# Start-up preamble on all compute engines: tiled matmuls into PSUM, PSUM reads by Vector and Scalar, and a new GpSimd block writing the input buffers

A Trainium2 kernel in raw Bass, reviewed for correctness before it was run.

## The reference

~~~python
import numpy as np
import jax
import jax.numpy as jnp
def _softmax(x, axis=-1):
    return jax.nn.softmax(x, axis=axis)
def _gelu(x):
    return jax.nn.gelu(x, approximate=True)
def _silu(x):
    return jax.nn.silu(x)
def _sigmoid(x):
    return jax.nn.sigmoid(x)
def _layernorm(x, axis=-1, eps=1e-05):
    m = jnp.mean(x, axis=axis, keepdims=True)
    v = jnp.var(x, axis=axis, keepdims=True)
    return (x - m) / jnp.sqrt(v + eps)
def _scatter_add(tgt, idx, src, axis=0):
    return tgt.at[idx].add(src)
def _segment_sum(src, seg, n):
    return jax.ops.segment_sum(src, seg, n)
kernel_name = 'mk_vit_tower_cls_d1_tok_img256_r4_d1f86f'
def setup_inputs(seed: int=0):
    np.random.seed(seed)
    _w = jnp.asarray
    def _rec_inputs():
        import jax
        import jax.numpy as jnp
        _rk = jax.random.key(seed)
        x = -0.000928989 + 1.00043 * jax.random.normal(jax.random.fold_in(_rk, 1), (64, 64, 64, 1), jnp.float32)
        cls_tok = 0.02 * jax.random.normal(jax.random.fold_in(_rk, 5), (1, 1, 64), jnp.float32)
        return (x, cls_tok)
    x, cls_tok = _rec_inputs()
    def _L0_tok_setup():
        import jax, jax.numpy as jnp
        import numpy as np
        L = 4
        M1 = 12
        M2 = 12
        BN_EPS = 1e-05
        def _fourier_layer(v, W1, W2):
            B, C, Sx, Sy = v.shape
            x_ft = jnp.fft.rfft2(v)
            out1 = jnp.einsum('bixy,ioxy->boxy', x_ft[:, :, :M1, :M2], W1)
            out2 = jnp.einsum('bixy,ioxy->boxy', x_ft[:, :, -M1:, :M2], W2)
            out_ft = jnp.zeros((B, C, Sx, Sy // 2 + 1), jnp.complex64)
            out_ft = out_ft.at[:, :, :M1, :M2].set(out1)
            out_ft = out_ft.at[:, :, Sx - M1:, :M2].set(out2)
            return jnp.fft.irfft2(out_ft, s=(Sx, Sy))
        key = jax.random.key(seed)
        ks = jax.random.split(key, 10)
        B, S, d_a, d_v, d_u = (16, 64, 3, 32, 1)
        return {'x': jax.random.normal(ks[0], (B, S, S, 1), jnp.float32), 'p_w': jax.random.normal(ks[1], (d_a, d_v), jnp.float32) * 0.3, 'p_b': jax.random.normal(ks[2], (d_v,), jnp.float32) * 0.1, 'fw1': jax.random.normal(ks[3], (L, d_v, d_v, M1, M2, 2), jnp.float32) * (1.0 / d_v), 'fw2': jax.random.normal(ks[4], (L, d_v, d_v, M1, M2, 2), jnp.float32) * (1.0 / d_v), 'w_w': jax.random.normal(ks[5], (L, d_v, d_v), jnp.float32) * (1.0 / np.sqrt(d_v)), 'w_b': jax.random.normal(ks[6], (L, d_v), jnp.float32) * 0.1, 'bn_g': jnp.ones((L, d_v), jnp.float32), 'bn_b': jnp.zeros((L, d_v), jnp.float32), 'q_w': jax.random.normal(ks[7], (d_v, d_u), jnp.float32) * 0.3, 'q_b': jax.random.normal(ks[8], (d_u,), jnp.float32) * 0.1}
    _L0_tok_all = _L0_tok_setup()
    _L0_tok_in = {k: v for k, v in _L0_tok_all.items() if k in ('p_w', 'p_b', 'fw1', 'fw2', 'w_w', 'w_b', 'bn_g', 'bn_b', 'q_w', 'q_b')}
    del _L0_tok_all
    def _L0_attn_setup():
        import jax, jax.numpy as jnp
        import numpy as np
        HEADS = 8
        EPS = 1e-05
        def _ln(t, w, b, headc):
            m = jnp.mean(t, axis=-1, keepdims=True)
            d = t - m
            std = jnp.sqrt(jnp.sum(d * d, axis=-1, keepdims=True) / (headc - 1))
            return w * (d / (std + EPS)) + b
        key = jax.random.key(seed)
        B, N, C = (32, 1024, 64)
        headc = C // HEADS
        x = jax.random.normal(key, (B, N, C), dtype=jnp.float32)
        return {'x': x, 'kln_weight': jnp.ones((HEADS, 1, headc), dtype=jnp.float32), 'kln_bias': jnp.zeros((HEADS, 1, headc), dtype=jnp.float32), 'vln_weight': jnp.ones((HEADS, 1, headc), dtype=jnp.float32), 'vln_bias': jnp.zeros((HEADS, 1, headc), dtype=jnp.float32)}
    _L0_attn_all = _L0_attn_setup()
    _L0_attn_in = {k: v for k, v in _L0_attn_all.items() if k in ('kln_weight', 'kln_bias', 'vln_weight', 'vln_bias')}
    del _L0_attn_all
    def _L0_ffn_setup():
        import jax, jax.numpy as jnp
        import numpy as np
        NUM_EXPERTS = 8
        TOP_K = 2
        B, S, D = (8, 2048, 64)
        def _moe(tokens, router_w, w1, b1, w2, b2):
            N = tokens.shape[0]
            E = router_w.shape[0]
            logits = tokens.astype(jnp.float32) @ router_w.astype(jnp.float32).T
            probs = jax.nn.softmax(logits, axis=-1)
            rw, re = jax.lax.top_k(probs, TOP_K)
            if TOP_K > 1:
                rw = rw / jnp.maximum(rw.sum(-1, keepdims=True), 1e-12)
            rw = rw.astype(tokens.dtype)
            combine = jnp.zeros((N, E), tokens.dtype).at[jnp.arange(N)[:, None], re].set(rw)
            out = tokens
            for e in range(E):
                h = jax.nn.gelu(tokens @ w1[e] + b1[e], approximate=False)
                y = h @ w2[e] + b2[e]
                out = out + combine[:, e:e + 1] * y
            return out
        key = jax.random.key(seed)
        ks = jax.random.split(key, 4)
        scale = 1.0 / np.sqrt(D).astype(np.float32)
        return {'input_embeddings': jax.random.normal(ks[0], (B, S, D), jnp.float32), 'router_w': jax.random.normal(ks[1], (NUM_EXPERTS, D), jnp.float32) * scale, 'w1': jax.random.normal(ks[2], (NUM_EXPERTS, D, D), jnp.float32) * scale, 'b1': jnp.zeros((NUM_EXPERTS, D), jnp.float32), 'w2': jax.random.normal(ks[3], (NUM_EXPERTS, D, D), jnp.float32) * scale, 'b2': jnp.zeros((NUM_EXPERTS, D), jnp.float32)}
    _L0_ffn_all = _L0_ffn_setup()
    _L0_ffn_in = {k: v for k, v in _L0_ffn_all.items() if k in ('router_w', 'w1', 'b1', 'w2', 'b2')}
    del _L0_ffn_all
    return {'x': x, 'cls_tok': cls_tok, 'L0_tok_p_w': _L0_tok_in['p_w'], 'L0_tok_p_b': _L0_tok_in['p_b'], 'L0_tok_fw1': _L0_tok_in['fw1'], 'L0_tok_fw2': _L0_tok_in['fw2'], 'L0_tok_w_w': _L0_tok_in['w_w'], 'L0_tok_w_b': _L0_tok_in['w_b'], 'L0_tok_bn_g': _L0_tok_in['bn_g'], 'L0_tok_bn_b': _L0_tok_in['bn_b'], 'L0_tok_q_w': _L0_tok_in['q_w'], 'L0_tok_q_b': _L0_tok_in['q_b'], 'L0_attn_kln_weight': _L0_attn_in['kln_weight'], 'L0_attn_kln_bias': _L0_attn_in['kln_bias'], 'L0_attn_vln_weight': _L0_attn_in['vln_weight'], 'L0_attn_vln_bias': _L0_attn_in['vln_bias'], 'L0_ffn_router_w': _L0_ffn_in['router_w'], 'L0_ffn_w1': _L0_ffn_in['w1'], 'L0_ffn_b1': _L0_ffn_in['b1'], 'L0_ffn_w2': _L0_ffn_in['w2'], 'L0_ffn_b2': _L0_ffn_in['b2']}
def reference(x, cls_tok, L0_tok_p_w, L0_tok_p_b, L0_tok_fw1, L0_tok_fw2, L0_tok_w_w, L0_tok_w_b, L0_tok_bn_g, L0_tok_bn_b, L0_tok_q_w, L0_tok_q_b, L0_attn_kln_weight, L0_attn_kln_bias, L0_attn_vln_weight, L0_attn_vln_bias, L0_ffn_router_w, L0_ffn_w1, L0_ffn_b1, L0_ffn_w2, L0_ffn_b2):
    import jax
    import jax.numpy as jnp
    def _L0_tok_ref(x, p_w, p_b, fw1, fw2, w_w, w_b, bn_g, bn_b, q_w, q_b):
        import jax, jax.numpy as jnp
        import numpy as np
        L = 4
        M1 = 12
        M2 = 12
        BN_EPS = 1e-05
        def _fourier_layer(v, W1, W2):
            B, C, Sx, Sy = v.shape
            x_ft = jnp.fft.rfft2(v)
            out1 = jnp.einsum('bixy,ioxy->boxy', x_ft[:, :, :M1, :M2], W1)
            out2 = jnp.einsum('bixy,ioxy->boxy', x_ft[:, :, -M1:, :M2], W2)
            out_ft = jnp.zeros((B, C, Sx, Sy // 2 + 1), jnp.complex64)
            out_ft = out_ft.at[:, :, :M1, :M2].set(out1)
            out_ft = out_ft.at[:, :, Sx - M1:, :M2].set(out2)
            return jnp.fft.irfft2(out_ft, s=(Sx, Sy))
        B, Sx, Sy, _ = x.shape
        gx = jnp.broadcast_to(jnp.linspace(0.0, 1.0, Sx, dtype=jnp.float32)[None, :, None, None], (B, Sx, Sy, 1))
        gy = jnp.broadcast_to(jnp.linspace(0.0, 1.0, Sy, dtype=jnp.float32)[None, None, :, None], (B, Sx, Sy, 1))
        h = jnp.concatenate([x, gx, gy], axis=-1)
        v = h @ p_w + p_b
        v = jnp.transpose(v, (0, 3, 1, 2))
        for i in range(L):
            W1 = fw1[i, ..., 0] + 1j * fw1[i, ..., 1]
            W2 = fw2[i, ..., 0] + 1j * fw2[i, ..., 1]
            x1 = _fourier_layer(v, W1, W2)
            x2 = jnp.einsum('bcxy,cd->bdxy', v, w_w[i]) + w_b[i][None, :, None, None]
            v = x1 + x2
            mean = jnp.mean(v, axis=(0, 2, 3), keepdims=True)
            var = jnp.var(v, axis=(0, 2, 3), keepdims=True)
            v = (v - mean) * jax.lax.rsqrt(var + BN_EPS)
            v = v * bn_g[i][None, :, None, None] + bn_b[i][None, :, None, None]
            if i < L - 1:
                v = jax.nn.relu(v)
        out = jnp.einsum('bcxy,cu->bxyu', v, q_w) + q_b
        return jnp.squeeze(out)
    def _L0_attn_ref(x, kln_weight, kln_bias, vln_weight, vln_bias):
        import jax, jax.numpy as jnp
        import numpy as np
        HEADS = 8
        EPS = 1e-05
        def _ln(t, w, b, headc):
            m = jnp.mean(t, axis=-1, keepdims=True)
            d = t - m
            std = jnp.sqrt(jnp.sum(d * d, axis=-1, keepdims=True) / (headc - 1))
            return w * (d / (std + EPS)) + b
        B, N, C = x.shape
        headc = C // HEADS
        qkv = x.reshape(B, N, HEADS, headc).transpose(0, 2, 1, 3)
        k = _ln(qkv, kln_weight, kln_bias, headc)
        v = _ln(qkv, vln_weight, vln_bias, headc)
        kv = jnp.einsum('bhnd,bhne->bhde', k, v) / N
        out = jnp.einsum('bhnd,bhde->bhne', qkv, kv)
        out = out.transpose(0, 2, 1, 3).reshape(B, N, C)
        return out + x
    def _L0_ffn_ref(input_embeddings, router_w, w1, b1, w2, b2):
        import jax, jax.numpy as jnp
        import numpy as np
        NUM_EXPERTS = 8
        TOP_K = 2
        B, S, D = (8, 2048, 64)
        def _moe(tokens, router_w, w1, b1, w2, b2):
            N = tokens.shape[0]
            E = router_w.shape[0]
            logits = tokens.astype(jnp.float32) @ router_w.astype(jnp.float32).T
            probs = jax.nn.softmax(logits, axis=-1)
            rw, re = jax.lax.top_k(probs, TOP_K)
            if TOP_K > 1:
                rw = rw / jnp.maximum(rw.sum(-1, keepdims=True), 1e-12)
            rw = rw.astype(tokens.dtype)
            combine = jnp.zeros((N, E), tokens.dtype).at[jnp.arange(N)[:, None], re].set(rw)
            out = tokens
            for e in range(E):
                h = jax.nn.gelu(tokens @ w1[e] + b1[e], approximate=False)
                y = h @ w2[e] + b2[e]
                out = out + combine[:, e:e + 1] * y
            return out
        b, s, d = input_embeddings.shape
        tokens = input_embeddings.reshape(b * s, d)
        return _moe(tokens, router_w, w1, b1, w2, b2).reshape(b, s, d)
    h = _L0_tok_ref(x, L0_tok_p_w, L0_tok_p_b, L0_tok_fw1, L0_tok_fw2, L0_tok_w_w, L0_tok_w_b, L0_tok_bn_g, L0_tok_bn_b, L0_tok_q_w, L0_tok_q_b)
    h = jnp.concatenate([jnp.broadcast_to(cls_tok, (h.shape[0], 1, h.shape[2])), h], axis=1)
    h = h + _L0_attn_ref(_layernorm(h, axis=-1), L0_attn_kln_weight, L0_attn_kln_bias, L0_attn_vln_weight, L0_attn_vln_bias)
    h = h + _L0_ffn_ref(_layernorm(h, axis=-1), L0_ffn_router_w, L0_ffn_w1, L0_ffn_b1, L0_ffn_w2, L0_ffn_b2)
    return h
_drawn_inputs = setup_inputs
def setup_inputs(seed=0):
    import zlib
    import numpy as np
    out = dict(_drawn_inputs(seed))
    spreads = {'L0_tok_bn_g': (1.0, 0.2),
     'L0_tok_bn_b': (0.0, 0.1),
     'L0_attn_kln_weight': (1.0, 0.2),
     'L0_attn_kln_bias': (0.0, 0.424),
     'L0_attn_vln_weight': (1.0, 0.2),
     'L0_attn_vln_bias': (0.0, 0.378),
     'L0_ffn_b1': (0.0, 0.715),
     'L0_ffn_b2': (0.0, 0.496)}
    factors = {'L0_tok_p_b': 8.0, 'L0_tok_w_b': 8.0}
    for name, (base, spread) in spreads.items():
        noise = np.random.default_rng([zlib.crc32(name.encode()), seed]).standard_normal(out[name].shape)
        drawn = base * np.exp(spread * noise) if base else spread * noise
        out[name] = jnp.asarray(drawn.astype(out[name].dtype))
    for name, factor in factors.items():
        out[name] = (out[name] * factor).astype(out[name].dtype)
    return out
~~~

## The kernel before

This version passed the check below.

Parts that the change does not touch are left out, as marked.

~~~python
import numpy as np
import concourse.bass as bass
from concourse import mybir
from contextlib import ExitStack
BATCH, SIDE, CHANNELS, LAYERS = 64, 64, 32, 4
KX_HALF, KY = 12, 12
KX = 2 * KX_HALF
POSITIONS = SIDE * SIDE
QUAD = 4
QUADS = BATCH // QUAD
PAIRS = QUADS // 2
FEATURE_ROWS = 3
BN_EPS = 1e-5
HEADS, HEAD_DIM = 8, 8
DIM = HEADS * HEAD_DIM
EXPERTS = 8
TOKENS = SIDE + 1
LN_EPS = 1e-5
SLOTS = BATCH // 2 + 1
def transform_tables():
    kx = np.concatenate([np.arange(KX_HALF), np.arange(SIDE - KX_HALF, SIDE)]).astype(np.float64)
    ky = np.arange(KY, dtype=np.float64)
# ... lines 23 to 32 left out
    fx[0, :, 1], fx[1, :, 1] = -np.sin(ang), np.cos(ang)
    order = (np.arange(4)[:, None] + 4 * np.arange(16)[None, :]).reshape(-1)
    ang = 2 * np.pi * np.outer(kx, pos[order]) / SIDE
    ix = np.zeros((2, KX, 2, SIDE))
# ... lines 37 to 41 left out
    ang = 2 * np.pi * np.outer(ky, pos) / SIDE
    weight = np.where(ky == 0, 1.0, 2.0)[:, None] / SIDE
    iy = np.zeros((4, KY, 2, 4, SIDE))
    for x in range(4):
# ... lines 46 to 49 left out
def shape_tables():
    line = np.linspace(0.0, 1.0, SIDE, dtype=np.float32)
    grids = np.ones((FEATURE_ROWS, SIDE, SIDE), np.float32)
    grids[0] = line[:, None]
    grids[1] = line[None, :]
    p = np.arange(128)
    ident = np.eye(128, dtype=np.float32)
    average = (p[:, None] % 32 == p[None, :] % 32).astype(np.float32) / QUAD
    image_of = (p[:, None] // 32 == np.arange(32)[None, :]).astype(np.float32)
    split_rows = ((p[:, None] % 64 == np.arange(32)[None, :])).astype(np.float32)
    head = np.arange(64) // HEAD_DIM
    heads = (head[:, None] == head[None, :]).astype(np.float32) / np.float32(TOKENS)
    heads = np.concatenate([heads, heads])
    picks = np.tile(np.repeat(np.eye(EXPERTS, dtype=np.float32), 64, axis=1), (3, 1))
    falling = np.tile(np.arange(EXPERTS, 0, -1, dtype=np.float32), (128, 1))
    return (grids.reshape(FEATURE_ROWS, POSITIONS),
            np.ascontiguousarray(np.concatenate([ident, average, image_of, heads, falling, split_rows], axis=1)), picks)
def tower_kernel(nc, images, p_rows, p_cols, mode_w, conv_w, layer_cols, q_cols, cls_tok, head_rows,
                 router_t, w1_t, b1_cols, w2_rows, b2_rows, fy_d, fx_d, ix_d, iy_d, grids_d, masks_d, picks_d, out):
    fp32 = mybir.dt.float32
    ALU = mybir.AluOpType
    ACT = mybir.ActivationFunctionType
    AX = mybir.AxisListType
    raw_d = nc.dram_tensor("raw_maps", [LAYERS, QUADS, 128, POSITIONS], fp32, kind="Internal").ap()
    mixed_d = nc.dram_tensor("mixed_modes", [2 * KX, KY // 2, CHANNELS, 2 * BATCH], fp32, kind="Internal").ap()
    half_d = nc.dram_tensor("half_inverse", [KY * 2, 4, 16, BATCH * CHANNELS], fp32, kind="Internal").ap()
    tok_d = nc.dram_tensor("token_maps", [BATCH, 8, 512], fp32, kind="Internal").ap()
    ctx = ExitStack()
    with ctx:
        def sem(name):
            return ctx.enter_context(nc.semaphore(name))
# ... lines 81 to 83 left out
        MODES = KX * KY * BATCH
        with nc.sbuf_tensor("inputs", [128, 2 * POSITIONS], fp32) as inputs:
            pass
        inputs_r = ctx.enter_context(nc.sbuf_tensor("inputs_r", [128, 2 * POSITIONS], fp32r))
        with nc.sbuf_tensor("modes_region", [128, MODES], fp32) as modes_region:
            pass
        MODES_R = 4 * 2048 + 2 * 1024 + 4 * 128 + 2 * 256
        modes_r = ctx.enter_context(nc.sbuf_tensor("modes_r", [128, MODES_R], fp32r))
        ctx.enter_context(nc.sbuf_tensor("rest_of_modes", [128, MODES - MODES_R], fp32))
        AT_ARENA = 2 * POSITIONS + MODES
        arena = ctx.enter_context(nc.sbuf_tensor("arena", [128, 53032 - AT_ARENA], fp32))
        ps = ctx.enter_context(nc.psum_tensor("ps", [128, 8, 512], fp32))
# ... lines 96 to 112 left out
        at_half = take(2 * 2048)
        vin = [view(at_in + s * POSITIONS, POSITIONS) for s in range(2)]
        vmap = [view(at_map + s * POSITIONS, POSITIONS) for s in range(2)]
        modes = view(at_modes, KX * KY * BATCH).rearrange("p (y x b) -> p y x b", y=KY, x=KX)
# ... lines 117 to 140 left out
        fx = view(take(48), 48)
        ix = view(take(256), 256)
        iy = view(take(256), 256)
        masks = view(take(128 + 128 + 32 + 64 + 8 + 32), 392)
        ident, average, image_of = masks[:, 0:128], masks[:, 128:256], masks[:, 256:288]
        head_mask, falling, split_rows = masks[:, 288:352], masks[:, 352:360], masks[:, 360:392]
        wbd = view(take(128), 128)
        lcols = view(take(3), 3)
        qcols = view(take(2), 2)
        p0 = view(take(32), 32)
        prow = view(take(32), 32)
        pcol = view(take(4), 4)
        prt = view(take(128), 128)
        p0c = view(take(32), 32)
        prc = view(take(32), 32)
        estage = [view(take(128), 128) for _ in range(2)]
        mv = view(take(2), 2)
        tiny = view(take(8), 8)
        sc, sh = view(take(1), 1), view(take(1), 1)
        proj = view(take(32), 32)
        qbias = view(take(1), 1)
        eps_col = view(take(1), 1)
        hrow = [view(at_img + s * 1024, 1024) for s in range(2)]
        tables_in = sem("tables_in")
        zeroed = sem("zeroed")
        grids_in = sem("grids_in")
        layer_in = sem("layer_in")
        t_ready = sem("t_ready")
        t_prod = sem("t_prod")
        e_copied = sems("e_copied")
        f_in = sems("f_in")
        f_high, f_low = sem("f_high"), sem("f_low")
        t_split = sem("t_split")
        r_copied = sems("r_copied")
        g_high, g_low = sem("g_high"), sem("g_low")
        ld = [sems("ld_a"), sems("ld_b")]
        relu_done = sem("relu_done")
        transposed = sem("transposed")
        dft_full = sem("dft_full")
        part_a, part_v = sem("part_a"), sem("part_v")
        xs_full = sem("xs_full")
        modes_a, modes_v = sem("modes_a"), sem("modes_v")
        w_in = sems("w_in", 4)
        signed = sem("signed")
        mix_full = sems("mix_full")
        mix_ev = sems("mix_ev")
        mix_st = sems("mix_st")
        kx_in = sems("kx_in")
        ix_full = sems("ix_full")
# ... lines 190 to 206 left out
        COLS = SLOTS * DIM
        MAPS = (BATCH // 2) * DIM
        TCOLS = SLOTS * 128
# ... lines 210 to 261 left out
        J_CT = J_UP + 12
        J_OUT = J_CT + 3
        SPREAD = tuple((c, min(1024, TCOLS - c)) for c in range(0, TCOLS, 1024))
        PROJECTED = [QUADS - 2, QUADS - 1, *range(QUADS - 2)]
        GROUPS = ((14, 2), (0, 4), (4, 4), (8, 4), (12, 2))
        ENDS = (2, 6, 10, 14, 16)
        NORMED = ((BATCH // 2, 1), *((2 * a, 2 * n) for a, n in GROUPS))
        PARTS = ((0, 2048), (2048, 2048), (4096, 128))
# ... lines 270 to 275 left out
        def sync_constants(sp):
            sp.dma_start(as_slots(h0)[:, BATCH // 2, :], cls_tok.broadcast_to([128, DIM])).then_inc(tok_in, 16)
            sp.dma_start(hrows.rearrange("p (a d) -> p a d", a=4),
                         head_rows.unsqueeze(0).broadcast_to([128, 4, DIM])).then_inc(tok_in, 16)
            for i in range(2):
                rows = slice(64 * i, 64 * i + 64)
# ... lines 282 to 307 left out
        def first_root(act, i):
# ... lines 309 to 311 left out
            if which == 0:
                nc.scalar.activation(s3[:, sl], s2[:, sl], ACT.Sqrt, bias=eps_col, scale=1.0 / DIM)\
                    .then_inc(ln_root, 1)
            else:
                nc.scalar.activation(g3[:, hd], g2[:, hd], ACT.Sqrt, bias=0.0, scale=1.0 / (HEAD_DIM - 1))\
                    .then_inc(ln_root, 1)
        def scalar_tokens(act):
# ... lines 319 to 322 left out
            def last_root(i, a, n):
                act.wait_ge(ln_sum, 2 * len(NORMED) + 1 + i)
                nc.scalar.activation(s3[:, a:a + n], s2[:, a:a + n], ACT.Sqrt, bias=eps_col, scale=1.0 / DIM)\
                    .then_inc(ln_root, 1)
            for k, (at, n) in zip((J_N1T, J_N1T2, J_N1C), PARTS):
# ... lines 328 to 349 left out
        def tensor_tokens(pe):
# ... lines 351 to 354 left out
            def turn(k, tiles, source, rows):
                begin(k)
                for i, t in enumerate(tiles):
                    last = nc.tensor.transpose(cols(k, rows, 2048)[:, 128 * i:128 * i + 128], source[:, t, :],
                                               ident)
                last.then_inc(job_full[k % 2], 1)
# ... lines 361 to 371 left out
            nc.tensor.matmul(cols(J_KVC, low, 64), k3[low, BATCH // 2, :], v3[low, BATCH // 2, :], start=True,
                             stop=True).then_inc(job_full[J_KVC % 2], 1)
            for e, k in ((0, J_KV), (1, J_KV2)):
                begin(k)
# ... lines 376 to 479 left out
        def vector_first_norms(dve, link, a, n, k):
# ... lines 481 to 491 left out
            link(nc.vector.tensor_tensor(as_slots(n1)[:, sl, :], d3, wide(s4), ALU.mult))
            nc.vector.tensor_tensor(hsum[:, at], h0[:, at], n1[:, at], ALU.add).then_inc(n1_ready, 1)
            n3, d3, q3 = (as_heads(t)[:, hd, :] for t in (n1, dev, sq))
            wide = lambda t: t[:, hd].unsqueeze(2).broadcast_to([128, n * HEADS, HEAD_DIM])
# ... lines 496 to 514 left out
        def vector_chain(dve, links):
# ... lines 516 to 542 left out
            def last_norm(i, a, n):
# ... lines 544 to 552 left out
                link(nc.vector.reciprocal(s4[:, a:a + n], s3[:, a:a + n]))
                nc.vector.tensor_tensor(as_slots(n2)[:, a:a + n, :], d3, wide(s4), ALU.mult).then_inc(n2_ready, 1)
            def attended(k, at):
                wait_full(dve, k)
# ... lines 557 to 566 left out
            nc.vector.tensor_tensor(h1[0:BATCH, MAPS:COLS], hsum[0:BATCH, MAPS:COLS], ps[0:64, bank(J_CLST), 0:64],
                                    ALU.add).then_inc(job_ev[J_CLST % 2], 1)
            wait_evacuated(dve, J_CLST)
            last_norm(2, 32, 1)
# ... lines 571 to 617 left out
            nc.vector.tensor_copy(pick[0:24], picks[0:24]).then_inc(split_ready, 1)
            nc.vector.tensor_tensor(hsum, h1, n2, ALU.add).then_inc(n2_ready, 1)
            for i in (0, 2):
                k, (at, n) = J_CT + i, PARTS[i]
# ... lines 622 to 657 left out
        MIX_ORDER = [("mix", 0), ("mix", 1)]
# ... lines 659 to 661 left out
        RING = KY // 2
        AHEAD = 4
        @block.sync
        def _(sp):
            for s in from_one:
                sp.sem_inc(s, 1)
            for dst, src in ((img[0:BATCH, :], images), (fy.rearrange("p h n -> p (h n)"), fy_d), (fx, fx_d),
                             (ix[0:96, :], ix_d), (iy[0:96, :], iy_d), (masks, masks_d), (qcols, q_cols),
                             (pcol[0:32, :], p_cols), (p0, p_rows[0:1, :].broadcast_to([128, 32]))):
                sp.dma_start(dst, src).then_inc(tables_in, 16)
            sp.wait_ge(zeroed, 4)
            for row in (BATCH, 96):
# ... lines 674 to 688 left out
            HEAD = 4 * QUAD * CHANNELS
# ... lines 690 to 739 left out
            def input_load(l, q, s, h):
                sp.dma_start(half(vin[s], h), raw_half(l - 1, q, h)).then_inc(ld[s][h], 16)
            def output_pass(l, first):
                sp.wait_ge(ix_st[0], 16 * RING * (l + 1))
# ... lines 744 to 778 left out
                with sp.Fori(0, PAIRS - 1) as it:
                    steps(it, True)
                steps(PAIRS - 1, False)
            def spectrum_pass(l):
# ... lines 783 to 798 left out
            def features(u):
                for row in (0, 64):
                    sp.dma_start(img[row:row + 32, :], images[32 * u:32 * u + 32, :]).then_inc(f_in[u], 16)
            layer_tables(0)
            sp.wait_ge(transposed, 2)
# ... lines 804 to 807 left out
            mix(0)
            output_pass(0, True)
            with sp.Fori(1, LAYERS) as l:
                spectrum_pass(l)
# ... lines 812 to 832 left out
            sync_tokens(sp)
        @block.scalar
        def _(act):
            def part_evac(l, q, s, c, halves=(0, 1)):
# ... lines 837 to 856 left out
            def relu(p, it, s, h):
                act.wait_ge(ld[s][h], 16 * (input_use(p, it) + 1))
                nc.scalar.activation(half(vin[s], h), half(vin[s], h), ACT.Relu, bias=sh, scale=sc)\
                    .then_inc(relu_done, 1)
            def mix(l):
                for what, n in MIX_ORDER:
                    if what == "mix":
                        s, i = n % 2, RING * l + n // 2
                        act.wait_ge(mix_full[s], i + 1)
                        if s == 0:
                            act.wait_ge(mix_st[n // 2 % 2], 64 * (RING // 2 * l + n // 4))
                        nc.scalar.copy(mixed[n // 2 % 2][:, s],
                                       ps[:, 2 * s:2 * s + 2, 0:384].rearrange("p h (k b) -> p h k b", b=BATCH))\
                            .then_inc(mix_ev[s], 1)
                    else:
                        for ky in (2 * n, 2 * n + 1):
                            act.wait_ge(ix_full[0], KY * l + ky + 1)
                            act.wait_ge(ix_st[ky % 2], 16 * (RING * l + n))
                            nc.scalar.copy(xhalf[ky % 2].rearrange("p (b o) -> p b o", o=CHANNELS)[:, :, 0:16],
                                           ps[:, 4:6, :].rearrange("p h (b o) -> p (h b) o", o=16))\
                                .then_inc(ix_ev[0], 1)
            def map_evac(l, it, s, h):
                act.wait_ge(out_full[h], QUADS * l + 2 * it + s + 1)
                if h == 0:
                    act.wait_ge(map_st[s], past(32 * (PAIRS * l + it)))
                    act.wait_ge(stat_done[s], past(PAIRS * l + it))
                nc.scalar.copy(half(vmap[s], h).rearrange("p (b n) -> p b n", b=4), ps[:, 4 * h:4 * h + 4, :])\
                    .then_inc(out_ev[h], 1)
            def norm_root(l):
                act.wait_ge(bn_p, 2 * l + 2)
                nc.scalar.activation(tiny[:, 3:4], ps[:, 1, 0:1], ACT.Sqrt, bias=eps_col).then_inc(bn_s, 1)
            act.wait_ge(zeroed, 5)
            part_evac(0, 0, 0, 0)
            act.wait_ge(xs_full, past(1))
            nc.scalar.copy(spect[:, 0:288], ps[:, 4, 0:288]).then_inc(modes_a, 1)
            def features_high(u):
                act.wait_ge(f_in[u], 48 if u == 0 else 32)
                nc.scalar.copy(feats[u], img).then_inc(f_high, 1)
            features_high(0)
            with act.Fori(0, PAIRS) as it:
                for s in range(2):
                    modes_evac(2 * it + s, s, x_step(0, 2 * it + s))
            mix(0)
            act.wait_ge(mix_ev[1], RING)
            nc.scalar.copy(exphigh, expconv).then_inc(t_split, 1)
            nc.scalar.copy(iyhigh[0:96], iy[0:96]).then_inc(t_split, 1)
            def g_part(it, s):
                act.wait_ge(g_in[s], 64 * (it + 1))
                q = 2 * it + s
                if not isinstance(q, int) or q >= 2:
                    act.wait_ge(out_full[1], q - 1)
                nc.scalar.copy(ghigh[s][0:96], gtile[s][0:96]).then_inc(g_high, 1)
            def first_output(it, more=True):
                for s in range(2):
                    if more or s == 0:
                        g_part(it + s, 1 - s)
# ... lines 913 to 922 left out
            with act.Fori(1, LAYERS) as l:
# ... lines 924 to 942 left out
                with act.Fori(0, PAIRS - 2) as it:
                    for s in range(2):
                        spectrum(l, it, s, True)
                for q in range(QUADS - 4, QUADS):
                    spectrum(l, q // 2, q % 2, q + 3 < QUADS)
# ... lines 948 to 957 left out
                with act.Fori(0, PAIRS - 1) as it:
                    output(l, it, False)
                output(l, PAIRS - 1, True)
                norm_root(l)
            act.wait_ge(bn_v, 3 * LAYERS + 2)
# ... lines 963 to 975 left out
            scalar_tokens(act)
        @block.tensor
        def _(pe):
            def y_transform(l, q, s, c):
                pe.wait_ge(transposed, 2 * c + 2)
                blocks = vmap[s].rearrange("p (h d m) -> p h d m", h=2, d=16)
                for h in range(2):
# ... lines 983 to 985 left out
                    for d in range(8 * h, 8 * h + 8):
                        for yh in range(2):
                            last = nc.tensor.matmul(ps[:, d // 4, 96 * (d % 4):96 * (d % 4) + 96],
                                                    blocks[:, yh, d], fy[:, yh, :], start=(yh == 0), stop=(yh == 1))
                    last.then_inc(dft_full, 1)
            def x_transform(l, q, s, c, x):
# ... lines 992 to 996 left out
                for ky in range(KY):
                    last = nc.tensor.matmul(ps[:, 4 + 2 * s + ky // 6, 48 * (ky % 6):48 * (ky % 6) + 48],
                                            part[s][:, 4 * ky:4 * ky + 4, :].rearrange("p j c -> p (j c)"), fx,
                                            start=True, stop=True)
                last.then_inc(xs_full, 1)
            def mix(l):
                pe.wait_ge(modes_a, past(x_step(l, QUADS)))
                pe.wait_ge(modes_v, past(x_step(l, QUADS)))
                for what, n in MIX_ORDER:
                    if what == "mix":
# ... lines 1007 to 1010 left out
                        for k in range(KX_HALF):
                            for m in range(2):
                                last = nc.tensor.matmul(
                                    ps[64 * m:64 * m + 64, 2 * s + k // 6, 64 * (k % 6):64 * (k % 6) + 64],
                                    wring[n % AHEAD][0:64, KX_HALF * m + k, :], modes[0:64, n, KX_HALF * m + k, :],
                                    start=True, stop=True)
                        last.then_inc(mix_full[s], 1)
                    else:
                        pe.wait_ge(kx_in[n % 2], 32 * (RING // 2 * l + n // 2 + 1))
                        rows = kxin[n % 2][0:96].rearrange("k (o e b) -> k e b o", e=2, b=BATCH)
                        for e in range(2):
                            for h in range(2):
                                pe.wait_ge(ix_ev[h], KY * l + 2 * n + e)
                                for g in range(2):
                                    last = nc.tensor.matmul(ps[:, 4 + 2 * h + g, :], ix[0:96, 128 * h:128 * h + 128],
                                                            rows[:, e, 32 * g:32 * g + 32, :], start=True, stop=True)
                                last.then_inc(ix_full[h], 1)
            def map_out(l, it, s, stationary, source, ready):
                for h in range(2):
                    ready(h)
                    pe.wait_ge(out_ev[h], past(QUADS * l + 2 * it + s))
                    for i in range(2):
                        if h:
                            pe.wait_ge(ix_ev[i], KY * (l + 1))
                        else:
                            pe.wait_ge(mix_ev[i], RING * (l + 1))
                    for n in range(4 * h, 4 * h + 4):
                        nc.tensor.matmul(ps[:, n, :], stationary, source[:, 512 * n:512 * n + 512],
                                         start=True, stop=False)
                    if h == 0:
                        pe.wait_ge(g_in[s], 64 * (PAIRS * l + it + 1))
                    for n in range(4 * h, 4 * h + 4):
                        for g in range(2):
                            last = nc.tensor.matmul(ps[:, n, 256 * g:256 * g + 256], gtile[s][0:96, 2 * n + g, :],
                                                    iy[0:96, :], start=False, stop=(g == 1))
                    last.then_inc(out_full[h], 1)
            def norm_sums(l):
                for h in range(2):
                    pe.wait_ge(out_ev[h], past(QUADS * (l + 1)))
                for k in range(2):
                    pe.wait_ge(bn_v, 3 * l + 1 + k)
                    nc.tensor.matmul(ps[:, k, 0:1], average, (mv if k == 0 else tiny)[:, 0:1], start=True, stop=True)\
                        .then_inc(bn_p, 1)
            pe.wait_ge(tables_in, 16 * 9)
            y_transform(0, 0, 0, 0)
            x_transform(0, 0, 0, 0, 0)
            pe.wait_ge(layer_in, 80)
            pe.wait_ge(t_ready, 2)
            nc.tensor.matmul(ps[:, 0, 0:32], pcol[0:32, 0:1].broadcast_to([32, 128]), wbd[0:32, 0:32],
                             start=True, stop=True)
            nc.tensor.matmul(ps[:, 1, 0:32], prt[0:32, :], wbd[0:32, 0:32], start=True, stop=True)\
                .then_inc(t_prod, 1)
            pe.wait_ge(modes_a, past(1))
            pe.wait_ge(modes_v, past(1))
            with pe.Fori(0, PAIRS) as it:
                for s in range(2):
                    pe.wait_ge(e_copied[s], it + 1)
                    pe.wait_ge(modes_a, past(2 * it + s))
                    pe.wait_ge(modes_v, past(2 * it + s))
                    for h in range(2):
                        last = nc.tensor.matmul(ps[:, 4 + 2 * s + h, 0:288], estage[s], spect[:, 288 * h:288 * h + 288],
                                                start=True, stop=True)
                    last.then_inc(xs_full, 1)
            mix(0)
            def first_output(it, u):
                for s in range(2):
                    q = 2 * it + s
                    pe.wait_ge(r_copied[s], it + 1)
                    pe.wait_ge(g_low, q + 1)
                    for h in range(2):
                        pe.wait_ge(out_ev[h], past(q))
                        for i in range(2):
                            for n in range(4 * h, 4 * h + 4):
                                nc.tensor.matmul(ps[:, n, :], rstage[s][i], feats[u][:, 512 * n:512 * n + 512],
                                                 start=(i == 0), stop=False)
                        for n in range(4 * h, 4 * h + 4):
                            for g in range(2):
                                dst = ps[:, n, 256 * g:256 * g + 256]
                                tile = 2 * n + g
                                nc.tensor.matmul(dst, ghigh[s][0:96, tile, :], iyhigh[0:96], start=False, stop=False)
                                nc.tensor.matmul(dst, ghigh[s][0:96, tile, :], iylow[0:96], start=False, stop=False)
                                last = nc.tensor.matmul(dst, glow[s][0:96, tile, :], iyhigh[0:96], start=False,
                                                        stop=(g == 1))
                        last.then_inc(out_full[h], 1)
# ... lines 1095 to 1105 left out
            with pe.Fori(1, LAYERS) as l:
# ... lines 1107 to 1118 left out
                with pe.Fori(0, PAIRS) as it:
                    for s in range(2):
                        halves = 2 * (QUADS * (2 * l - 1) + 2 * it + s)
                        map_out(l, it, s, wbd, vin[s], lambda h: pe.wait_ge(relu_done, halves + h + 1))
                norm_sums(l)
            pe.wait_ge(bn_v, 3 * LAYERS + 1)
            nc.tensor.matmul(ps[:, 7, 0:1], tiny[:, 6:7].broadcast_to([128, 128]), tiny[:, 7:8], start=True, stop=True)\
                .then_inc(bn_p, 1)
            def project(source, it, s, h):
                if h == 0:
                    pe.wait_ge(proj_ev[s], past(it))
                for n in range(4):
                    last = nc.tensor.matmul(ps[32 * n:32 * n + 32, 2 * s + h, :], proj,
                                            half(source, h)[:, 512 * n:512 * n + 512], start=True, stop=True)
                if h:
                    last.then_inc(proj_full[s], 1)
            for s in range(2):
                for h in range(2):
                    project(vmap[s], 0, s, h)
            with pe.Fori(1, PAIRS) as it:
                for s in range(2):
                    for h in range(2):
                        pe.wait_ge(ld[s][h], 16 * input_use(2 * LAYERS - 2, it))
                        project(vin[s], it, s, h)
            tensor_tokens(pe)
        @block.vector
        def _(dve):
            links = [0]
            def link(ins):
                links[0] += 1
                ins.then_inc(vchain, 1)
                dve.wait_ge(vchain, links[0])
            def part_evac(l, q, s, c, halves=(0, 1)):
                for h in halves:
                    dve.wait_ge(dft_full, past(2 * c + h + 1))
                    if h == 0 and not isinstance(c, int):
                        dve.wait_ge(xs_full, past(x_step(l, q) - 1))
                    for ri in range(2):
                        src = ps[64:128, 2 * h:2 * h + 2, 0:384].rearrange("p b (c n) -> p n b c", c=4)
                        last = nc.vector.tensor_copy(
                            part[s][64 * ri:64 * ri + 64, :, 16 * h + 1:16 * h + 16:2]
                            .rearrange("p k (b c) -> p k b c", c=4), src[:, 48 * ri:48 * ri + 48])
                    last.then_inc(part_v, 1)
            def modes_evac(q, s, c):
                dve.wait_ge(xs_full, past(c + 1))
                for j in range(2, 4):
                    for ri in range(2):
                        src = ps[32 * j:32 * j + 32, 4 + 2 * s:6 + 2 * s, 0:288]\
                            .rearrange("p h (y r x) -> p h y r x", y=6, r=2)[:, :, :, ri, :]
                        dst = modes[32 * ri:32 * ri + 32, :, :, bass.ds(QUAD * q + j, 1)]\
# ... lines 1169 to 1175 left out
            def block_transpose(l, q, s, c, h):
# ... lines 1177 to 1179 left out
                xs = slice(32 * h, 32 * h + 32)
                nc.vector.transpose(y_rows(vmap[s])[:, xs], x_y(vin[s])[:, xs]).then_inc(transposed, 1)
            def mix(l):
                def sign(ky):
                    w = wring[ky % AHEAD][32:64, :, 0:32]
                    dve.wait_ge(w_in[ky % AHEAD], 16 * (KY // AHEAD * l + ky // AHEAD + 1))
                    nc.vector.tensor_scalar(w, w, -1.0, None, ALU.mult).then_inc(signed, 1)
                for ky in range(AHEAD - 1):
                    sign(ky)
# ... lines 1189 to 1208 left out
            def norm(l):
                for s in range(2):
                    dve.wait_ge(stat_done[s], past(PAIRS * (l + 1)))
                dve.wait_ge(layer_in, 80 * (l + 1))
                apart(dve)
                nc.vector.bn_aggr(out=mv, in_=bnst).then_inc(bn_v, 1)
                dve.wait_ge(bn_p, 2 * l + 1)
                dve.wait_ge(bn_v, 3 * l + 1)
                nc.vector.tensor_tensor(tiny[:, 1:2], mv[:, 0:1], ps[:, 0, 0:1], ALU.subtract).then_inc(t_ready, 1)
                dve.wait_ge(t_ready, 4 + 6 * l + 1)
                nc.vector.scalar_tensor_tensor(out=tiny[:, 0:1], in0=tiny[:, 1:2], scalar=tiny[:, 1:2],
                                               in1=mv[:, 1:2], op0=ALU.mult, op1=ALU.add).then_inc(bn_v, 1)
                nc.vector.tensor_tensor(tiny[:, 2:3], ps[:, 0, 0:1], lcols[:, 0:1], ALU.add).then_inc(t_ready, 1)
                dve.wait_ge(t_ready, 4 + 6 * l + 2)
                nc.vector.tensor_tensor(tiny[:, 4:5], lcols[:, 0:1], tiny[:, 2:3], ALU.subtract).then_inc(t_ready, 1)
                dve.wait_ge(bn_s, l + 1)
                nc.vector.reciprocal(tiny[:, 5:6], tiny[:, 3:4]).then_inc(t_ready, 1)
                dve.wait_ge(t_ready, 4 + 6 * l + 4)
                nc.vector.tensor_tensor(sc, tiny[:, 5:6], lcols[:, 1:2], ALU.mult).then_inc(t_ready, 1)
                dve.wait_ge(t_ready, 4 + 6 * l + 5)
                nc.vector.scalar_tensor_tensor(out=sh, in0=sc, scalar=tiny[:, 4:5], in1=lcols[:, 2:3],
                                               op0=ALU.mult, op1=ALU.add).then_inc(t_ready, 1)
                dve.wait_ge(t_ready, 4 + 6 * l + 6)
                nc.vector.tensor_copy(tiny[:, 6:7], sh).then_inc(bn_v, 1)
                dve.wait_ge(bn_v, 3 * l + 3)
                nc.vector.tensor_copy(tiny[:, 7:8], sh).then_inc(bn_ready, 1)
            nc.vector.memset(img[64:128, :], 0.0).then_inc(zeroed, 1)
            nc.vector.memset(prow, 0.0).then_inc(zeroed, 1)
            nc.vector.memset(wbd, 0.0).then_inc(zeroed, 1)
            nc.vector.memset(prt, 0.0).then_inc(zeroed, 1)
            nc.vector.memset(eps_col, BN_EPS).then_inc(zeroed, 1)
            dve.wait_ge(tables_in, 16 * 9)
            dve.wait_ge(grids_in, 48)
            dve.wait_ge(zeroed, 5)
            nc.vector.transpose(y_rows(vmap[0]), x_y(img)).then_inc(transposed, 2)
            exp3 = expand.rearrange("p (b c) -> p b c", c=CHANNELS)
            link(nc.vector.tensor_tensor(exp3, ident[:, 0:BATCH].unsqueeze(2).broadcast_to([128, BATCH, CHANNELS]),
                                         p0.unsqueeze(1).broadcast_to([128, BATCH, CHANNELS]), ALU.mult))
            nc.vector.tensor_tensor(exp3, exp3, prow.unsqueeze(1).broadcast_to([128, BATCH, CHANNELS]),
                                    ALU.add).then_inc(t_ready, 1)
            for row in (32, 96):
                last = nc.vector.tensor_copy(prt[0:32, row:row + FEATURE_ROWS], pcol[0:32, 1:4])
            last.then_inc(t_ready, 1)
            part_evac(0, 0, 0, 0)
            dve.wait_ge(xs_full, past(1))
            nc.vector.tensor_copy(spect[:, 288:576], ps[:, 5, 0:288]).then_inc(modes_v, 1)
            dve.wait_ge(t_ready, 1)
            for s in range(2):
                nc.vector.tensor_copy(estage[s], expand[:, 128 * s:128 * s + 128]).then_inc(e_copied[s], 1)
            dve.wait_ge(t_prod, 1)
            nc.vector.tensor_copy(p0c, ps[:, 0, 0:32])
            link(nc.vector.tensor_copy(prc, ps[:, 1, 0:32]))
            expc3 = expconv.rearrange("p (b c) -> p b c", c=CHANNELS)
            nc.vector.tensor_tensor(expc3, split_rows.unsqueeze(2).broadcast_to([128, 32, CHANNELS]),
                                    p0c.unsqueeze(1).broadcast_to([128, 32, CHANNELS]), ALU.mult).then_inc(t_ready, 1)
            dve.wait_ge(t_ready, 3)
            nc.vector.tensor_tensor(expc3, expc3, prc.unsqueeze(1).broadcast_to([128, 32, CHANNELS]),
                                    ALU.add).then_inc(t_ready, 1)
            dve.wait_ge(t_ready, 4)
            def expanded(it, more):
# ... lines 1269 to 1274 left out
            with dve.Fori(0, PAIRS - 1) as it:
                expanded(it, True)
            expanded(PAIRS - 1, False)
            def features_low(u):
# ... lines 1279 to 1294 left out
            def g_part(q, s):
                dve.wait_ge(g_high, q + 1)
                nc.vector.tensor_tensor(glow[s][0:96], gtile[s][0:96], ghigh[s][0:96].bitcast(fp32), ALU.subtract)\
                    .then_inc(g_low, 1)
            def first_output(it, more=True):
                for s in range(2):
                    q = 2 * it + s
# ... lines 1302 to 1334 left out
            dve.wait_ge(bn_ready, LAYERS)
            link(nc.vector.tensor_tensor(tiny[:, 1:2], sc, qcols[:, 0:1], ALU.mult))
            link(nc.vector.tensor_scalar(proj, image_of, tiny[:, 1:2], None, ALU.mult))
            nc.vector.tensor_scalar(tiny[:, 7:8], qcols[:, 0:1], 1.0 / QUAD, None, ALU.mult).then_inc(bn_v, 1)
            dve.wait_ge(bn_p, 2 * LAYERS + 1)
            nc.vector.tensor_tensor(qbias, ps[:, 7, 0:1], qcols[:, 1:2], ALU.add).then_inc(bn_v, 1)
            vector_chain(dve, links)
INPUTS = ["images", "p_rows", "p_cols", "mode_w", "conv_w", "layer_cols", "q_cols", "cls_tok", "head_rows",
          "router_t", "w1_t", "b1_cols", "w2_rows", "b2_rows", "fy", "fx", "ix", "iy", "grids", "masks", "picks"]
def laid_out(x, cls_tok, L0_tok_p_w, L0_tok_p_b, L0_tok_fw1, L0_tok_fw2, L0_tok_w_w, L0_tok_w_b, L0_tok_bn_g,
             L0_tok_bn_b, L0_tok_q_w, L0_tok_q_b, L0_attn_kln_weight, L0_attn_kln_bias, L0_attn_vln_weight,
# ... lines 1346 to 1353 left out
    layer_cols = np.tile(cols, (1, QUAD, 1))
    q_cols = np.stack([np.tile(a(L0_tok_q_w)[:, 0], QUAD), np.tile(a(L0_tok_q_b), 128)], axis=1)
    head_rows = np.stack([a(v).reshape(-1) for v in
                          (L0_attn_kln_weight, L0_attn_kln_bias, L0_attn_vln_weight, L0_attn_vln_bias)])
    fy, fx, ix, iy = transform_tables()
    grids, masks, picks = shape_tables()
    return {
        "images": a(x).reshape(BATCH, POSITIONS), "p_rows": p_rows, "p_cols": p_rows.T, "mode_w": mode_w,
        "conv_w": a(L0_tok_w_w), "layer_cols": layer_cols, "q_cols": q_cols, "cls_tok": a(cls_tok).reshape(1, DIM),
        "head_rows": head_rows, "router_t": a(L0_ffn_router_w).T, "w1_t": a(L0_ffn_w1).transpose(1, 0, 2),
        "b1_cols": a(L0_ffn_b1).reshape(EXPERTS // 2, 128).T, "w2_rows": a(L0_ffn_w2).reshape(EXPERTS // 2, 128, DIM)
        .transpose(1, 0, 2), "b2_rows": a(L0_ffn_b2), "fy": fy, "fx": fx, "ix": ix, "iy": iy, "grids": grids,
        "masks": masks, "picks": picks}
def kernel(**inputs):
    import concourse.bacc as bacc
# ... lines 1369 to 1372 left out
    for name in INPUTS:
        array = np.ascontiguousarray(laid[name])
        arrays[f"in_{name}"] = array
        args.append(nc.dram_tensor(f"in_{name}", array.shape, mybir.dt.from_np(array.dtype), kind="ExternalInput").ap())
    out = nc.dram_tensor("out_tokens", (BATCH, TOKENS, DIM), mybir.dt.float32, kind="ExternalOutput").ap()
# ... lines 1378 to 1381 left out
~~~

## The change

Before the tower starts, the change runs a short sequence of instruction forms that later stages could use. These are 32x32-tiled and 48-row matmuls, a Vector block transpose straight out of PSUM, an in-place multiply-reduce and an in-place Square in PSUM, both with accumulator outputs, and a sign flip on GpSimd. Results go to PSUM banks 0 to 5, to `vin`, and to `tiny` columns that the real computation overwrites. Of the four new semaphores, `tq`, `tp`, `tr` and `tu`, all but `tr` hand the banks from engine to engine and back before `y_transform` begins. The output of the tower is meant to stay the same.

~~~diff
--- before.py
+++ after.py
@@ -161,8 +161,9 @@
         qbias = view(take(1), 1)
         eps_col = view(take(1), 1)
         hrow = [view(at_img + s * 1024, 1024) for s in range(2)]
         tables_in = sem("tables_in")
+        tq, tp, tr, tu = sem("tq"), sem("tp"), sem("tr"), sem("tu")
         zeroed = sem("zeroed")
         grids_in = sem("grids_in")
         layer_in = sem("layer_in")
         t_ready = sem("t_ready")
@@ -884,8 +885,10 @@
                     .then_inc(out_ev[h], 1)
             def norm_root(l):
                 act.wait_ge(bn_p, 2 * l + 2)
                 nc.scalar.activation(tiny[:, 3:4], ps[:, 1, 0:1], ACT.Sqrt, bias=eps_col).then_inc(bn_s, 1)
+            act.wait_ge(tp, 1)
+            nc.scalar.activation(ps[:, 4:6, 0:128], ps[:, 4:6, 0:128], ACT.Square, accum_out=tiny[:, 3:4]).then_inc(tu, 1)
             act.wait_ge(zeroed, 5)
             part_evac(0, 0, 0, 0)
             act.wait_ge(xs_full, past(1))
             nc.scalar.copy(spect[:, 0:288], ps[:, 4, 0:288]).then_inc(modes_a, 1)
@@ -1051,8 +1054,17 @@
                     pe.wait_ge(bn_v, 3 * l + 1 + k)
                     nc.tensor.matmul(ps[:, k, 0:1], average, (mv if k == 0 else tiny)[:, 0:1], start=True, stop=True)\
                         .then_inc(bn_p, 1)
             pe.wait_ge(tables_in, 16 * 9)
+            pe.wait_ge(tq, 1)
+            for r in range(4):
+                for k in range(4):
+                    l_ = nc.tensor.matmul(ps[32*k:32*k+32, r, 0:384], ident[32*r:32*r+32, 32*r:32*r+32], masks[32*r:32*r+32, 0:384], start=True, stop=True)
+                    l_ = nc.tensor.matmul(ps[32*k:32*k+32, r, 384:512], ident[32*r:32*r+32, 32*r:32*r+32], masks[32*r:32*r+32, 0:128], start=True, stop=True)
+            for r in range(2):
+                l_ = nc.tensor.matmul(ps[:, 4+r, 0:128], ident[64*r:64*r+48, :], ident[64*r:64*r+48, :], start=True, stop=True)
+            l_.then_inc(tp, 1)
+            pe.wait_ge(tq, 3); pe.wait_ge(tu, 2)
             y_transform(0, 0, 0, 0)
             x_transform(0, 0, 0, 0, 0)
             pe.wait_ge(layer_in, 80)
             pe.wait_ge(t_ready, 2)
@@ -1140,8 +1152,14 @@
                     for h in range(2):
                         pe.wait_ge(ld[s][h], 16 * input_use(2 * LAYERS - 2, it))
                         project(vin[s], it, s, h)
             tensor_tokens(pe)
+        @block.gpsimd
+        def _(pool):
+            pool.dma_start(vin[1][:, 0:32], images[0:1,0:32].broadcast_to([128,32])).then_inc(tr, 16)
+            pool.wait_ge(tr, 16)
+            nc.gpsimd.tensor_scalar(vin[1][32:64, 0:32], vin[1][32:64, 0:32], -1.0, None, ALU.mult).then_inc(tu, 1)
+            nc.gpsimd.tensor_scalar(vin[1][96:128, 0:32], vin[1][96:128, 0:32], -1.0, None, ALU.mult)
         @block.vector
         def _(dve):
             links = [0]
             def link(ins):
@@ -1232,8 +1250,13 @@
                 nc.vector.tensor_copy(tiny[:, 6:7], sh).then_inc(bn_v, 1)
                 dve.wait_ge(bn_v, 3 * l + 3)
                 nc.vector.tensor_copy(tiny[:, 7:8], sh).then_inc(bn_ready, 1)
             nc.vector.memset(img[64:128, :], 0.0).then_inc(zeroed, 1)
+            dve.wait_ge(tables_in,144)
+            dve.sem_inc(tq, 1)
+            dve.wait_ge(tp, 1)
+            nc.vector.transpose(vin[0][:, 0:2048].rearrange("p (k c) -> p c k", k=64)[:, 0:32, 0:32], ps[:, 0:2, :].rearrange("p s (x c) -> p c x s", c=32)).then_inc(tq, 1)
+            nc.vector.tensor_tensor_reduce(out=ps[:, 2:4, 0:384], in0=ps[:, 2:4, 0:384], in1=masks[:, 0:384].unsqueeze(1).broadcast_to([128, 2, 384]), scale=1.0, scalar=0.0, op0=ALU.mult, op1=ALU.add, accum_out=tiny[:, 4:5]).then_inc(tq, 1)
             nc.vector.memset(prow, 0.0).then_inc(zeroed, 1)
             nc.vector.memset(wbd, 0.0).then_inc(zeroed, 1)
             nc.vector.memset(prt, 0.0).then_inc(zeroed, 1)
             nc.vector.memset(eps_col, BN_EPS).then_inc(zeroed, 1)
~~~

## The check

The check is the build for the chip, then a run in the instruction-level simulator with its race detector on. The run must end, and the outputs must be finite and agree with the reference within bounds. The ways it can end:

A. it passes
B. a data race: two accesses to the same memory (SBUF, PSUM or DRAM) that nothing orders, a PSUM bank conflict among them
C. a semaphore race: a wait that different increments can meet, or an increment or clear that is not ordered with a wait and can change what the wait sees
D. deadlock or hang: instructions wait on each other for ever, whether the build finds the cycle, the simulator stops, or the run times out
E. NaN or inf turns up in an output or on the way
F. wrong values: finite, but they differ from the reference by more than the check allows
G. a read of memory that was never written or still holds another tile's data, or an access out of bounds
H. the build refuses the kernel: no space, an operand or instruction that the hardware rules do not allow, or a check of the builder such as low-precision accumulation
I. the chip stops the program with an error

## The review, before the run

**Semaphore counts.** `tq` is raised three times by Vector: `dve.sem_inc(tq, 1)`, the transpose and the reduce. PE waits for 1, then 3. `tp` is raised once, by the last preamble matmul, and read by Vector and Scalar. `tr` gets 16 from one DMA and is awaited at 16. `tu` gets one from Scalar and one from GpSimd, and `pe.wait_ge(tu, 2)` needs both, so neither increment can stand in for the other.

**Deadlock.** Sync issues all nine `tables_in` DMAs (9 x 16 = 144) before `sp.wait_ge(zeroed, 4)`. Vector can therefore pass its new `dve.wait_ge(tables_in,144)` with `zeroed` at 1. It then raises `tq`, PE raises `tp`, and Vector finishes the memsets. Scalar needs only `tp` before `zeroed` 5. GpSimd depends on nobody. No cycle.

**PSUM banks.** The 32-row tiles write bank `r`, so different row tiles never share a bank and quadrant. Columns 0:384 and 384:512 on four quadrants fill banks 0 to 3. A second `start=True` clears the written-bits but not the data (the Trainium skill, "PSUM — Partial Sum Buffer"). Banks 4 and 5 get 128 partitions by 128 columns, exactly what Scalar reads. Vector uses banks 0 to 3 while Scalar uses 4 and 5. PE returns to them only after `tq` 3 and `tu` 2. Safe.

**`tiny` columns 3 and 4.** Both accumulator writes complete before PE passes its second pair of waits. Later uses in `norm` and `norm_root` follow PE's work. Safe.

**`vin[0]`.** The transpose writes columns 0:1024. It is covered by `tq`, and later `zeroed` increments follow it on the same engine. Safe.

**`vin[1]`, the place that deserves least trust.** The GpSimd DMA fills `vin[1][:, 0:32]`, and `pool.wait_ge(tr, 16)` orders it before both sign flips. The first flip, on partitions 32:64, carries `.then_inc(tu, 1)`. The second is

`nc.gpsimd.tensor_scalar(vin[1][96:128, 0:32], vin[1][96:128, 0:32], -1.0, None, ALU.mult)`

It has no increment, and nothing follows it in the GpSimd block. PE's wait on `tu` proves only that the first flip finished, because the increment precedes the second in program order. Within the block, no engine learns that the second completed.

Those bytes are written again within the same block. `input_load` does `sp.dma_start(half(vin[s], h), ...)` for `s = 1`, whose first half should cover columns 0:32 on all 128 partitions. Scalar's relu rewrites the half in place. `feats[1]` probably overlays the same region through `inputs_r`, and would be written even earlier. None of these is ordered after the second flip. In time the flip ends long before, but no semaphore path says so. A detector that works by ordering reports an unordered write against write or read. Outputs would still be right, since the flip lands in scratch.

**Build risks.** The transpose takes a `[128, 32, 16, 2]` source into a `[128, 32, 32]` destination. The element counts agree (1024), but a shape check could object. Row tile 96 for the stationary and moving operands is not visible in the old code. The array page of the skill ("TensorE: Matmul & The Clock Gate") allows 0, 32, 64 and 96. `tensor_tensor_reduce` takes one PSUM and one SBUF input, which is allowed. GpSimd touches SBUF only.

**Uninitialised reads and numerics.** `masks` and `ident` are loaded under `tables_in`. `masks[:, 0:384]` lies inside 392 columns. Every PSUM element read has been written. All values are finite and none reaches an output.

Chances: A 13%, B 61%, C 3%, D 2%, E 1%, F 2%, G 2%, H 15%, I 1%.

Forecast: B

## The result

The version failed with a data race.

~~~text
RaceCondition: Single-core race (core 0)
WRITE(inputs_r) without proper synchronization with prior op WRITE(inputs) which is Pool instruction #8, but this WRITE is only synchronized with Pool instructions through #7.
Prior Instruction I-4391 :  PL TensorScalarPtr out=[dt.float32@inputs_set+790528:[[8192, 32], [1, 32]]] in=[dt.float32@inputs_set+790528:[[8192, 32], [1, 32]], -1] op0=AluOpType.mult reverse0=False op1=AluOpType.bypass reverse1=False apply_transpose=False is_tensor_scalar_addr=False is_scalar_tensor_tensor=False is_tensor_tensor_scan=False negate_second_output=False 
Current Instruction I-1243 : ACT TensorCopy wait:S[f_in1]>=32 out=[dt.float32r@inputs_r_set+4096:[[8192, 128], [1, 4096]]] in=[dt.float32@arena_set+15872:[[26408, 128], [1, 4096]]]  update:S[f_high]++1
~~~

## Why

**The fault.** The new GpSimd block issues two sign flips on the same columns:

`nc.gpsimd.tensor_scalar(vin[1][32:64, 0:32], vin[1][32:64, 0:32], -1.0, None, ALU.mult).then_inc(tu, 1)`
`nc.gpsimd.tensor_scalar(vin[1][96:128, 0:32], vin[1][96:128, 0:32], -1.0, None, ALU.mult)`

Only the first signals. The second carries no increment and is the last line of the GpSimd section, so no other engine's work inside the `nc.Block()` can wait for its end.

**The prior access.** The message gives the output at element 790528 with a partition step of 8192, which is `2 * POSITIONS`. Partition 96 starts at 96 x 8192 = 786432, and 790528 - 786432 = 4096. That is partitions 96 to 127, 32 columns from column 4096 of `inputs`, where `vin[1]` begins if `at_in` is 0. It is the second flip, "Pool instruction #8". The first flip fits "through #7".

**The current access.** It is a Scalar copy that waits for `S[f_in1]>=32`, writes 128 x 4096 elements of `inputs_r` from column 4096, and raises `f_high`. In the code this is `features_high` with `u` equal to 1: `nc.scalar.copy(feats[u], img).then_inc(f_high, 1)`. The `inputs` tensor is opened and closed with `pass`, and `inputs_r` is allocated next with the same shape, as a second view of the same bytes. The copy therefore covers all the bytes of the flip.

**Why the order stops at #7.** GpSimd raises `tu` on the first flip. PE has `pe.wait_ge(tq, 3); pe.wait_ge(tu, 2)`, then runs `y_transform` and `x_transform`, whose last matmul raises `xs_full`. Scalar waits with `act.wait_ge(xs_full, past(1))` before the first feature copy. That chain carries the first flip to Scalar and nothing later. The `f_in[1]` wait, raised by Sync's image-row DMAs, adds no later Pool instruction, as the message says.

**Repair.** None is shown. The smallest one that keeps both flips visible is to append `.then_inc(tu, 1)` to the second flip and to raise PE's wait from 2 to 3 (not run). Both halves are needed. With three increments and a wait of 2, Scalar's increment and the first flip's could still release PE before the second flip ends. With a wait of 3, the existing chain from PE to Scalar carries both flips. This is a real cure, since it adds a wait for the missing completion. Moving the one increment from the first flip to the second would keep the wait at 2, but it relies on the second completion implying the first (not run).

**Not involved.** The reported pair does not touch the tiled matmuls, the transpose out of PSUM, the multiply-reduce, the Square, or the GpSimd DMA, which `pool.wait_ge(tr, 16)` orders before the flips.

**Not settled.** The tool printed one race, so the run does not show whether others follow it, or whether the outputs would have agreed. The build did not refuse the transpose, the reduce or row tile 96. The definition of `feats` and the call with `u` equal to 1 are in lines left out, but the message's offsets and semaphore names identify both.

## On a chip

The ordering is missing on a chip as well: a wait is released by the completion of the instruction that carries the increment, and consecutive Pool instructions do not fence one another across the Q7 cores (the Trainium skill, "GPSIMD Engine Reference"). A flip that ran late would spoil 32 columns of `feats[1]` on partitions 96 to 127, which the `first_output` matmuls read. The flip is very short and its rival comes after several stages, so harm looks unlikely, but nothing shown measures that.

## The review in hindsight

The review was right in both letter and line. What decided it was asking, for each write in the new block, which instruction signals its completion. That showed `.then_inc(tu, 1)` on the first flip and nothing after the second.

It listed `input_load`, relu and `feats[1]` as later writers and said `feats[1]` would come first, which is the pair the tool printed. The word "probably" could have been firmer for the overlay of the two tensors. `inputs` is released by `pass`, and `inputs_r` follows at once with the same shape.

One sentence was loose: "Outputs would still be right, since the flip lands in scratch". By the review's own overlay argument the bytes become `feats[1]`, a matmul operand. The flip is harmless if it ends before the copy. That is a matter of timing, not of scratch space.

## What to carry to other kernels

When one engine issues several writes and signals once, find the instruction that carries the increment: that increment tells a waiter nothing about work issued after it. Within a block, no other engine's work is ordered after a last write that neither carries an increment nor is followed by one, however early it runs. When a signal is added that a wait has to cover, raise the wait by the same amount, or other increments can meet it. Look for later users under every name that shares the bytes, since here the clash was between `inputs` and `inputs_r`.
